# A change to a kernel

A Trainium2 kernel in raw Bass. Each change is traced through the code before it is run; then its result is given, and at the end why.

## The inputs

From the reference program:

~~~python
kernel_name = 'mk_vit_tower_cls_d1_tok_img1024_r4_2d10aa'
~~~

The reference program's inputs, by name, type and shape:

~~~text
x: float32 [8, 256, 64, 2]
cls_tok: float32 [1, 1, 256]
L0_tok_log_dt: float32 [256]
L0_tok_inv_A_real: float32 [256, 64]
L0_tok_A_imag: float32 [256, 64]
L0_tok_B_ri: float32 [256, 64, 2]
L0_attn_W_kqv: float32 [768, 256]
L0_attn_W_proj: float32 [256, 256]
L0_attn_q_norm_w: float32 [16]
L0_attn_k_norm_w: float32 [16]
L0_ffn_ln1_g: float32 [256]
L0_ffn_ln1_b: float32 [256]
L0_ffn_ln2_g: float32 [256]
L0_ffn_ln2_b: float32 [256]
L0_ffn_wq: float32 [256, 256]
L0_ffn_bq: float32 [256]
L0_ffn_wk: float32 [256, 256]
L0_ffn_bk: float32 [256]
L0_ffn_wv: float32 [256, 256]
L0_ffn_bv: float32 [256]
L0_ffn_wo: float32 [256, 256]
L0_ffn_bo: float32 [256]
L0_ffn_gate_w: float32 [256, 8]
L0_ffn_gate_b: float32 [8]
L0_ffn_w1: float32 [8, 256, 1024]
L0_ffn_b1: float32 [8, 1024]
L0_ffn_w2: float32 [8, 1024, 256]
L0_ffn_b2: float32 [8, 256]
~~~

## The kernel

This version passes the check below. Parts that the changes do not touch are left out, as marked.

~~~python
from contextlib import ExitStack
import numpy as np
import concourse.bass as bass
from concourse import mybir
F32 = mybir.dt.float32
BF16 = mybir.dt.bfloat16
I32 = mybir.dt.int32
U32 = mybir.dt.uint32
ALU = mybir.AluOpType
ACT = mybir.ActivationFunctionType
AX = mybir.AxisListType.X
P = 128
B = 8
SEQ = 256
T = SEQ + 1
C = 256
HEADS = 16
D = C // HEADS
NS = 64
KC = C // P
TILES = 2 + B * SEQ // P
PARTS = 6
KS = PARTS * D
# ... lines 24 to 27 left out
SLOT_TILES = 24
SLOTS = SLOT_TILES * P
ROW = 2 * C + 1
NEG = -1.0e30
NO_ROW = 1 << 20
AB, AA = 64, 4
CH = 4
HC = 32
def constants():
# ... lines 37 to 51 left out
    valid = np.ones((P, TILES))
# ... lines 53 to 55 left out
    cols["prefer"] = np.tile(E - np.arange(E), (P, TILES))
    cols["full"] = np.tile(P * np.arange(TILES - 1), (P, E))
    cols["tile_no"] = np.tile(np.repeat(np.arange(SLOT_TILES), E), (P, 1))
    restart = np.ones((P, E, TILES))
# ... lines 60 to 62 left out
    for k, v in cols.items():
        at[k] = (off, v.shape[1])
        off += v.shape[1]
# ... lines 66 to 76 left out
    for k, v in halfs.items():
        atb[k] = (off, v.shape[1])
        off += v.shape[1]
    tableb = np.concatenate(list(halfs.values()), 1).astype(np.float32)
    out_row = np.full((P, TILES), NO_ROW)
    out_row[:B, 0] = np.arange(B) * T
    for b in range(B):
        for j in range(2):
            out_row[:, 2 + 2 * b + j] = b * T + 1 + j * P + p
    return table, at, tableb, atb, out_row.astype(np.int32)
def after(eng, semaphore, value):
    if not (isinstance(value, int) and value <= 0):
        eng.wait_ge(semaphore, value)
def col(x, n=1):
    return slice(x, x + n) if isinstance(x, int) else bass.ds(x, n)
def over(ap, axis, n):
    v = ap.unsqueeze(axis)
    shape = list(v.shape)
    shape[axis] = n
    return v.broadcast_to(shape)
class Layer:
    def __init__(self, name, causal):
        self.name, self.causal = name, causal
# ... lines 100 to 102 left out
def bass_vit_tower(nc, A, out, at, atb, n_table, n_tableb):
    ctx = ExitStack()
    with ctx:
        def sb(name, shape, dt=F32, where=None):
            return (where or ctx).enter_context(nc.sbuf_tensor(name, shape, dt))
        def sem(name):
            return ctx.enter_context(nc.semaphore(name))
# ... lines 110 to 114 left out
        x_seq = nc.dram_tensor("x_seq", [B, SEQ, C], F32, kind="Internal").ap()
        v_cls = [nc.dram_tensor(f"v_cls{n}", [B, C], F32, kind="Internal").ap() for n in range(2)]
        x_sorted = nc.dram_tensor("x_sorted", [SLOTS, ROW], F32, kind="Internal").ap()
        rows = sb("rows", [P, TILES, ROW])
        rows_i = rows[:, :, :].bitcast(I32)
        table = sb("table", [P, n_table])
        w1a = sb("w1a", [P, E, F])
        gate_in = sb("gate_in", [P, KC, E])
        lnv = sb("lnv", [P, 3 * C + E])
        stat3 = sb("stat3", [P, 2, 6])
        mv3 = sb("mv3", [P, 2, 2])
        ve3 = sb("ve3", [P, 2, 1])
        rstd3 = sb("rstd3", [P, 2, 1])
        half = sb("half", [P, 2])
        def tab(name, parts=P):
            o, n = at[name]
            return table[0:parts, o:o + n]
        ident = tab("ident")
        tok = ExitStack()
        zin = sb("zin", [P, 5, P], F32, tok)
        cin = sb("cin", [P, 2, B, P], F32, tok)
        zp = sb("zp", [P, 2, 8, P], F32, tok)
        zn = sb("zn", [P, 6, P], F32, tok)
        hre = [sb(f"hre{n}", [P, HC, AB], F32, tok) for n in range(2)]
        him = [sb(f"him{n}", [P, HC, AB], F32, tok) for n in range(2)]
        gre = [sb(f"gre{n}", [P, HC, AA, B], F32, tok) for n in range(2)]
# ... lines 141 to 148 stand in the diff
        tok.close()
        att = ExitStack()
        tableb = sb("tableb", [P, n_tableb], BF16, att)
        def tabb(name, parts=P):
            o, n = atb[name]
            return tableb[0:parts, o:o + n]
        identb = tabb("identb")
        wqkv = sb("wqkv", [P, KC, 3 * C], F32, att)
        wout = sb("wout", [P, KC, C], F32, att)
        vecs = sb("vecs", [P, 3 * C + 2 * C], F32, att)
        QT = [sb(f"QT{n}", [KS, HEADS, T], BF16, att) for n in range(2)]
        KT = [sb(f"KT{n}", [KS, HEADS, T], BF16, att) for n in range(2)]
        QTc = sb("QTc", [KS, HEADS, B], BF16, att)
        KTc = sb("KTc", [KS, HEADS, B], BF16, att)
        QZ = sb("QZ", [KS, HEADS, 31], BF16, att)
        KZ = sb("KZ", [KS, HEADS, 31], BF16, att)
# ... lines 165 to 170 stand in the diff
        rstd = sb("rstd", [P, 2, 1], F32, att)
        stat2 = sb("stat2", [P, 2, 6], F32, att)
        mv2 = sb("mv2", [P, 2, 2], F32, att)
        ve2 = sb("ve2", [P, 2, 1], F32, att)
# ... lines 175 to 194 stand in the diff
        OTc = sb("OTc", [P, GROUPS, B], F32, att)
# ... lines 196 to 205 stand in the diff
        w2 = sb("w2", [P, E, FC, C], F32, moe)
        b1t = sb("b1t", [P, E, FC], F32, moe)
        b2r = sb("b2r", [P, E, C], F32, moe)
        GP = 3
        gn = [sb(f"gn{n}", [P, 2, C], F32, moe) for n in range(GP)]
        gT = [sb(f"gT{n}", [P, 4, P], F32, moe) for n in range(GP)]
        lg = sb("lg", [P, TILES, E], F32, moe)
        lmax = sb("lmax", [P, TILES], F32, moe)
        lc = sb("lc", [P, TILES, E], F32, moe)
        oh = sb("oh", [P, TILES, E], F32, moe)
        tot = sb("tot", [P, E, TILES], F32, moe)
        cum = sb("cum", [P, E, TILES], F32, moe)
        nt = sb("nt", [P, E], F32, moe)
        big = sb("big", [P, E * (TILES - 1)], F32, moe)
        ct = sb("ct", [P, E], F32, moe)
        base = sb("base", [P, E], F32, moe)
        slotf = sb("slotf", [P, TILES], F32, moe)
        slot = sb("slot", [P, TILES], U32, moe)
        exf = sb("exf", [P, SLOT_TILES, E], F32, moe)
        exr = sb("exr", [P, SLOT_TILES], F32, moe)
        ex = sb("ex", [P, SLOT_TILES], I32, moe)
        XB = 4
        xst = [rows[:, n, :] for n in range(XB)]
        yo = [rows[:, 4 + n // 2, (n % 2) * C:(n % 2 + 1) * C] for n in range(XB)]
        midT = [rows[:, 6 + 2 * n:8 + 2 * n, 0:512].rearrange(
            "p t (k q) -> p t k q", q=P) for n in range(2)]
        w1s = [rows[:, 10 + 4 * n:14 + 4 * n, 0:512] for n in range(2)]
        xT = [sb(f"xT{n}", [P, KC, P], F32, moe) for n in range(2)]
        in_tab = sem("in_tab"); in_z = sem("in_z"); in_cls = sem("in_cls")
        in_ln = sem("in_ln"); in_w1 = sem("in_w1"); in_w2 = sem("in_w2"); in_moe = sem("in_moe"); in_tabb = sem("in_tabb")
        filled = sem("filled"); pad_stored = sem("pad_stored")
# ... lines 237 to 243 stand in the diff
            L = Layer(name, causal)
            L.in_w = sem(name + "_in_w"); L.in_vec = sem(name + "_in_vec"); L.stat = sem(name + "_stat")
            L.mv = sem(name + "_mv"); L.rstd = sem(name + "_rstd"); L.hn = sem(name + "_hn")
            L.hnT_ps = sem(name + "_hnT_ps"); L.hnT = sem(name + "_hnT"); L.kq_ps = sem(name + "_kq_ps")
            L.qk = sem(name + "_qk"); L.v_ps = sem(name + "_v_ps"); L.v = sem(name + "_v"); L.va = sem(name + "_va")
            L.parts = sem(name + "_parts"); L.rest = sem(name + "_rest")
            L.kt_ps = sem(name + "_kt_ps"); L.qt_ps = sem(name + "_qt_ps"); L.kt = sem(name + "_kt")
            L.qt = sem(name + "_qt"); L.cls = sem(name + "_cls"); L.col0 = sem(name + "_col0")
            L.sq_ps = sem(name + "_sq_ps")
            L.mx = sem(name + "_mx"); L.ms = sem(name + "_ms"); L.scq_ps = sem(name + "_scq_ps")
            L.mc = sem(name + "_mc"); L.m3_ps = sem(name + "_m3_ps"); L.m3 = sem(name + "_m3")
            L.sck_ps = sem(name + "_sck_ps"); L.ec = sem(name + "_ec"); L.vb = sem(name + "_vb")
            L.st_ps = sem(name + "_st_ps"); L.exp = sem(name + "_exp"); L.pv = sem(name + "_pv")
            L.ot_raw = sem(name + "_ot_raw"); L.to_ps = sem(name + "_to_ps"); L.on = sem(name + "_on")
            L.onT_ps = sem(name + "_onT_ps"); L.onT = sem(name + "_onT"); L.otc = sem(name + "_otc")
            L.pj_ps = sem(name + "_pj_ps"); L.h = sem(name + "_h"); L.v_out = sem(name + "_v_out")
            L.vc = sem(name + "_vc")
            if causal:
                L.rc = sem(name + "_rc"); L.turn = sem(name + "_turn"); L.root = sem(name + "_root")
            else:
                L.ck_ps = sem(name + "_ck_ps"); L.ck = sem(name + "_ck")
                L.stat_a = sem(name + "_stat_a"); L.mv_a = sem(name + "_mv_a"); L.rstd_a = sem(name + "_rstd_a")
                L.x2 = sem(name + "_x2"); L.hb = sem(name + "_hb")
            layers.append(L)
        r_stat = sem("r_stat"); r_mv = sem("r_mv"); r_rstd = sem("r_rstd")
        r_res = sem("r_res"); r_hn = sem("r_hn"); r_hb = sem("r_hb"); r_gn = sem("r_gn")
        r_gT_ps = sem("r_gT_ps"); r_gT = sem("r_gT"); r_lg_ps = sem("r_lg_ps"); r_lg = sem("r_lg")
        r_step = sem("r_step"); r_cnt_ps = sem("r_cnt_ps"); r_slot = sem("r_slot")
        r_ex = sem("r_ex"); sorted_out = sem("sorted_out")
        m_x = [sem(f"m_x{n}") for n in range(XB)]
        m_xT_ps = sem("m_xT_ps"); m_xT = sem("m_xT"); m_w = sem("m_w")
        m_midT_ps = sem("m_midT_ps"); m_midT = sem("m_midT"); m_y_ps = sem("m_y_ps"); m_yb = sem("m_yb")
        m_yo = sem("m_yo")
        m_out = [sem(f"m_out{n}") for n in range(XB)]
# ... lines 278 to 283 stand in the diff
            sp.dma_start(zin[:, :, :], A["z_in"]).then_inc(in_z, 16)
            sp.dma_start(cin[:, :, :, :], A["c_in"]).then_inc(in_z, 16)
            sp.dma_start(table[:, :], A["table"]).then_inc(in_tab, 16)
            sp.wait_ge(filled, 3)
            for n in range(SLOT_TILES):
                sp.dma_start(x_sorted[n * P:(n + 1) * P, :], pad).then_inc(pad_stored, 16)
            sp.wait_ge(pad_stored, 16 * SLOT_TILES)
            sp.dma_start(rows_i[:, :, 2 * C:ROW], A["out_row"].unsqueeze(2), allow_slow_non_contiguous=True).then_inc(in_cls, 16)
            sp.dma_start(rows[0:B, 0, C:2 * C], A["cls"]).then_inc(in_cls, 16)
            sp.dma_start(lnv[:, :], A["lnv"]).then_inc(in_ln, 16)
# ... lines 294 to 311 stand in the diff
                    sp.wait_ge(layers[0].h, B + 1)
# ... lines 313 to 318 stand in the diff
                sp.dma_start(VC[:, :, :], v_cls[n].rearrange("b (h d) -> h b d", d=D)).then_inc(L.vc, 16)
            L = layers[1]
            sp.wait_ge(L.h, B + 1)
            sp.wait_ge(L.otc, B)
            sp.dma_start(b1t[:, :, :], A["b1t"]).then_inc(in_moe, 16)
            sp.dma_start(b2r[:, :, :], A["b2r"]).then_inc(in_moe, 16)
            for e in range(E):
                sp.dma_start(w1b[:, e, :], A["w1"][e, P:C, :]).then_inc(in_w1, 16)
            for e in range(E):
                sp.dma_start(w2[:, e, :, :], A["w2"][e].rearrange("(k p) f -> p k f", p=P)).then_inc(in_w2, 16)
            sp.wait_ge(sorted_out, 16 * (TILES - 1))
            for n in range(XB):
                sp.dma_start(xst[n], x_sorted[n * P:(n + 1) * P, :]).then_inc(m_x[n], 16)
            with sp.Fori(1, SLOT_TILES // XB) as m:
                for n in range(XB):
                    sp.wait_ge(m_out[n], 16 * m)
                    sp.dma_start(xst[n], x_sorted[bass.ds((XB * m + n) * P, P), :]).then_inc(m_x[n], 16)
        def bank(n):
            return {4: bank4, 5: bank5, 6: bank6, 7: bank7}[n]
        def tile_x(c, j):
            return rows[:, col(2 * c + j), C:2 * C].rearrange("p o f -> p (o f)")
        def tile_n(c, j):
            return rows[:, col(2 * c + j), 0:C].rearrange("p o f -> p (o f)")
# ... lines 342 to 347 left out
        def score_t_ps(L, h, i):
            if L.causal:
                return psT[:, h % 4, i * SEQ:i * SEQ + SEQ - i * P]
            return psT[:, 2 * (h % 2) + i, 0:T]
        def weights(L, h, i):
            if L.causal:
                return PT[h % NPT][:, :, :].rearrange("p i q -> p (i q)")[:, i * SEQ:i * SEQ + SEQ - i * P]
            return PT[h % NPT][:, i, 0:T]
        def expert_tiles(eng, one):
            for n in range(XB):
                one(eng, 0, n)
            with eng.Fori(1, SLOT_TILES // XB - 1) as m:
                for n in range(XB):
                    one(eng, m, n)
            for n in range(XB):
                one(eng, SLOT_TILES // XB - 1, n)
        def expert_of(eng, s):
            return eng.value_load(ex[0:1, col(s)], min_val=0, max_val=E - 1)
# ... lines 366 to 385 left out
        def pe_stacks(pe, L, c, steps=range(4)):
            for s in steps:
                j, h0 = s // 2, 8 * (s % 2)
                for q, (st, ps, out_sem, used) in enumerate(((KSt, bank5, L.kt_ps, L.kt), (QSt, bank6, L.qt_ps, L.qt))):
# ... lines 390 to 395 left out
                    for n in range(8):
                        mm = pe.transpose(pv[0:KS, n * P:(n + 1) * P],
                                          st[:, j, h0 + n, :, :].rearrange("p a d -> p (a d)"), identb)
                    mm.then_inc(out_sem, 1)
        def pe_scores(pe, L, c, buf, h):
# ... lines 401 to 404 left out
            for j in range(2):
                if h >= 2 and j == 0:
                    pe.wait_ge(L.mx, 32 * (c - 1) + 2 * (h - 1))
                keys = slice(0, 1 + (j + 1) * P) if L.causal else slice(1, T)
# ... lines 409 to 422 left out
        def pe_class_queries(pe, L, c, buf):
            pe.wait_ge(L.mx, 32 * c)
            n = 1 if L.causal else T
# ... lines 426 to 429 left out
        def pe_turn_maxima(pe, L, c):
            pe.wait_ge(L.ms, 4 * c)
            pv = bank6[:, :].bitcast(BF16)
            for j in range(2):
                mm = pe.transpose(pv[0:KS, j * P:(j + 1) * P], MS[:, j, :, :].rearrange("p a h -> p (a h)"), identb)
            mm.then_inc(L.m3_ps, 1)
        def pe_class_keys(pe, L, c, buf):
# ... lines 437 to 439 left out
            for h in range(HEADS):
                pe.matmul(bank7[0:HEADS, 0:T], KZ[:, h, HEADS - 1 - h:2 * HEADS - 1 - h], QT[buf][:, h, :],
                          start=(h == 0), stop=False)
            pe.matmul(bank7[0:HEADS, 0:T], tabb("selc", KS), M3[buf][:, :], start=False, stop=True).then_inc(L.sck_ps, 1)
        def pe_scores_t(pe, L, c, buf, h):
            n = HEADS * (c - 1) + h
            after(pe, L.exp, n - 3 if L.causal else n - 1)
            for i in range(2):
                ps = score_t_ps(L, h, i)
                q0 = q_from(L, i)
                pe.matmul(ps, KT[buf][:, h, 1 + i * P:1 + (i + 1) * P], QT[buf][:, h, q0:T],
# ... lines 451 to 454 left out
                mm = pe.matmul(ps, tabb("sel", KS)[:, h * P:(h + 1) * P], M3[buf][:, q0:T],
                               start=False, stop=True, skip_group_check=True)
            mm.then_inc(L.st_ps, 1)
        def pe_values(pe, L, c, buf, g):
# ... lines 459 to 463 left out
            pe.matmul(bank4[:, 0:T], VB[:, 4 * g:4 * g + 4, :].rearrange("p h d -> p (h d)"), EC[:, :],
                      start=True, stop=False, skip_group_check=True)
            pe.wait_ge(L.exp, HEADS * (c - 1) + 4 * g + 4)
            for i in range(2):
                q0 = q_from(L, i)
                for k in range(4):
                    h = 4 * g + k
                    mm = pe.matmul(bank4[32 * k:32 * k + 32, q0:T], VA[buf][:, i, h, :], weights(L, h, i),
# ... lines 472 to 503 left out
        def pe_round(pe, L, k, buf, value=True, score=True, front=True, back=True):
            if value:
                pe.wait_ge(L.v, min(k + 2, B + 1) if isinstance(k, int) else k + 2)
# ... lines 507 to 562 left out
        def rounds(eng, L, one):
            one(eng, L, 0, 0, value=False, back=False)
            one(eng, L, 1, 1, back=False)
            with eng.Fori(0, 2) as m:
                one(eng, L, 2 * m + 2, 0)
                one(eng, L, 2 * m + 3, 1)
            one(eng, L, 6, 0)
            one(eng, L, 7, 1, front=False)
            one(eng, L, 8, 0, front=False, score=False)
            one(eng, L, 9, 1, front=False, score=False, value=False)
# ... lines 573 to 592 left out
        def pe_routing(pe):
            pe.wait_ge(in_ln, 32)
            with pe.Fori(0, TILES // 2 // GP) as m:
# ... lines 596 to 612 left out
            pe.matmul(bank5[:, 0:TILES * E], tab("before"), flat, start=True, stop=True)
            pe.matmul(bank6[:, 0:TILES * E], tab("ones"), flat, start=True, stop=True).then_inc(r_cnt_ps, 1)
# ... lines 615 to 639 left out
        def pe_expert_tile(pe, m, n):
            s = XB * m + n
            if not (isinstance(s, int) and s == SLOT_TILES - 1):
                pe_sorted_turn(pe, m + (n + 1) // XB, (n + 1) % XB)
            pe_hidden(pe, s, n)
            if not (isinstance(s, int) and s == 0):
                pe_result(pe, s - 1, (n - 1) % XB)
        def pe_experts(pe):
# ... lines 648 to 653 left out
            pe_result(pe, SLOT_TILES - 1, XB - 1)
# ... lines 655 to 662 left out
                if j == 0:
                    after(act, L.turn, 14 * c)
                act.activation(qk[:, j, :], bank7[:, :], ACT.Copy).then_inc(L.qk, 1)
        def act_v(act, L, c):
            if L.causal:
                act.wait_ge(L.v_ps, c + 1)
                after(act, L.va, c)
                if isinstance(c, int) and c == 1:
                    act.wait_ge(L.v_out, 16)
                act.activation(vt[:, :, :].rearrange("p j f -> p (j f)"), bank7[:, :], ACT.Copy).then_inc(L.v, 1)
        def act_square(act, L, c):
            if L.causal:
                act.wait_ge(L.turn, 14 * c + 3)
                act.activation(yb[:, :, :], ya[:, :, :], ACT.Square).then_inc(L.root, 1)
        def act_root(act, L, c):
            if L.causal:
                act.wait_ge(L.turn, 14 * c + 5)
                act.activation(root0[:, :], msq[:, :], ACT.Ln).then_inc(L.root, 1)
                act.wait_ge(L.root, 3 * c + 2)
                act.activation(root0[:, :], root0[:, :], ACT.Exp, scale=-0.5).then_inc(L.root, 1)
        def act_high(act, L, c, kq):
            if kq == 0:
                act.wait_ge(L.turn if L.causal else L.qk, 14 * c + 14 if L.causal else 2 * c + 2)
                after(act, L.kt_ps, 4 * c)
                after(act, L.qt_ps, 4 * c)
            st = (KSt, QSt)[kq]
            act.activation(st[:, :, :, 0, :], heads_of(ya if L.causal else qk, kq), ACT.Copy).then_inc(L.parts, 1)
        def act_mid(act, L, c, kq):
            st = (KSt, QSt)[kq]
            act.wait_ge(L.rest, 8 * c + kq + 1)
            act.activation(st[:, :, :, 3 if kq == 0 else 1, :], heads_of(yb, kq), ACT.Copy).then_inc(L.parts, 1)
        def act_stacks(act, L, c, buf, steps=range(4)):
            for s in steps:
                j, h0 = s // 2, 8 * (s % 2)
                act.wait_ge(L.kt_ps, 4 * c + s + 1)
                if s == 0:
                    after(act, L.st_ps, HEADS * (c - 2))
                    if isinstance(c, int) and c == 2:
                        act.wait_ge(L.cls, 2)
                act.activation(KT[buf][:, h0:h0 + 8, 1 + j * P:1 + (j + 1) * P],
                               bank5[:, :].bitcast(BF16)[0:KS, :].rearrange("p (h q) -> p h q", q=P),
                               ACT.Copy).then_inc(L.kt, 1)
        def act_maxima(act, L, c, buf):
            act.wait_ge(L.m3_ps, c)
            after(act, L.st_ps, HEADS * (c - 2))
            act.activation(M3[buf][:, 1:T], bank6[:, :].bitcast(BF16)[0:KS, 0:SEQ], ACT.Copy).then_inc(L.m3, 1)
        def act_exp(act, L, c, h):
            n = HEADS * (c - 1) + h
            act.wait_ge(L.st_ps, n + 1)
# ... lines 712 to 715 left out
            else:
                e = act.activation(PT[h % NPT][:, :, :], psT[:, 2 * (h % 2):2 * (h % 2) + 2, 0:T], ACT.Exp)
            e.then_inc(L.exp, 1)
        def act_out(act, L, c, g):
# ... lines 720 to 722 left out
            act.activation(OT[:, g, :], bank4[:, 0:T], ACT.Copy).then_inc(L.ot_raw, 1)
# ... lines 724 to 739 left out
        def act_round(act, L, k, buf, value=True, score=True, front=True, back=True):
            if value:
                act.wait_ge(L.sck_ps, k)
                after(act, L.pv, GROUPS * (k - 1))
                act.activation(EC[0:HEADS, :], bank7[0:HEADS, 0:T], ACT.Exp).then_inc(L.ec, 1)
# ... lines 745 to 793 left out
        def tok_operands(q, kind, width, k):
# ... lines 795 to 797 left out
            if kind == "g0":
# ... lines 799 to 801 left out
                return x, y, o, lambda t: t[:, 0:B * HC].rearrange("p (c j g) -> p c j g", c=B, j=4)
            zz = lambda n: pick(zn[:, k, :] if n == 2 else zp[:, n, k, :])
            if kind in ("g1", "g2"):
                w = B if kind == "g1" else 2 * B
# ... lines 806 to 810 left out
            else:
                w = width
# ... lines 813 to 817 left out
            return x, y, o, lambda t: t[:, 0:HC * w].rearrange("p (j g b) -> p j g b", j=4, g=8)
# ... lines 819 to 851 left out
        def dve_v(dve, L, c):
            if not L.causal:
                dve.wait_ge(L.v_ps, c + 1)
                after(dve, L.va, c)
                if isinstance(c, int) and c == 1:
                    dve.wait_ge(L.v_out, 16)
                dve.tensor_tensor(vt[:, :, :], bank7[:, :].rearrange("p (j f) -> p j f", j=2),
                                  over(vecs[:, 2 * C:3 * C], 1, 2), ALU.add).then_inc(L.v, 1)
        def rope_table(name, c, d0, d1):
            first = 0 if isinstance(c, int) and c == 0 else 1
# ... lines 862 to 872 left out
        def dve_squares(dve, L, c):
            if L.causal:
# ... lines 875 to 877 left out
                dve.tensor_scalar(msq[:, :], ss[:, :], 1.0 / D, 1e-18, ALU.mult, ALU.max).then_inc(L.turn, 1)
        def dve_scale(dve, L, c):
            if L.causal:
                k = 14 * c
                dve.wait_ge(L.root, 3 * c + 3)
                dve.tensor_tensor(tmp[:, :], root0[:, :], root0[:, :], ALU.mult).then_inc(L.turn, 1)
                dve.wait_ge(L.turn, k + 6)
                dve.tensor_tensor(tmp[:, :], tmp[:, :], msq[:, :], ALU.mult).then_inc(L.turn, 1)
                dve.wait_ge(L.turn, k + 7)
                dve.tensor_scalar(tmp[:, :], tmp[:, :], -0.5, 1.5, ALU.mult, ALU.add).then_inc(L.turn, 1)
                dve.wait_ge(L.turn, k + 8)
                dve.tensor_tensor(tmp[:, :], tmp[:, :], root0[:, :], ALU.mult).then_inc(L.turn, 1)
                dve.wait_ge(L.turn, k + 9)
                dve.scalar_tensor_tensor(tmp[:, :], ss[:, :], 1.0 / D, tmp[:, :], ALU.mult, ALU.mult).then_inc(L.turn, 1)
                dve.wait_ge(L.turn, k + 10)
                dve.tensor_scalar(tmp[:, :], tmp[:, :], 1e-6, None, ALU.add).then_inc(L.turn, 1)
                dve.wait_ge(L.turn, k + 11)
                dve.reciprocal(ss[:, :], tmp[:, :]).then_inc(L.turn, 1)
# ... lines 896 to 917 left out
        def dve_stacks(dve, L, c, buf, steps=range(4)):
            for s in steps:
                j, h0 = s // 2, 8 * (s % 2)
                dve.wait_ge(L.qt_ps, 4 * c + s + 1)
                if s == 0:
                    after(dve, L.st_ps, HEADS * (c - 2))
                    if isinstance(c, int) and c == 2:
                        dve.wait_ge(L.cls, 2)
                dve.tensor_copy(QT[buf][:, h0:h0 + 8, 1 + j * P:1 + (j + 1) * P],
                                bank6[:, :].bitcast(BF16)[0:KS, :].rearrange("p (h q) -> p h q", q=P)).then_inc(L.qt, 1)
        def dve_max(dve, L, c, h):
            dve.wait_ge(L.sq_ps, 32 * (c - 1) + 2 * h + 2)
            if L.causal:
                for j in range(2):
                    dve.tensor_reduce(NM[:, j, h:h + 1], score_ps(L, h, j), AX, ALU.max, negate=True).then_inc(L.mx, 1)
            else:
                dve.tensor_reduce(NM[:, :, h:h + 1], bank(5 + h % 2)[:, :].rearrange("p (j q) -> p j q", j=2),
                                  AX, ALU.max, negate=True).then_inc(L.mx, 2)
        def dve_maxima(dve, L, c):
            dve.wait_ge(L.mx, 32 * c)
            after(dve, L.m3_ps, c - 1)
            if not L.causal:
                dve.wait_ge(L.ck_ps, c)
                dve.scalar_tensor_tensor(NM[:, :, :], bank7[:, 0:2 * HEADS].rearrange("p (j h) -> p j h", j=2), -1.0,
                                         NM[:, :, :], ALU.mult, ALU.min).then_inc(L.ck, 1)
                dve.wait_ge(L.ck, c)
            ms = [MS[:, :, k, 0:HEADS] for k in range(3)]
            dve.tensor_copy(ms[0], NM[:, :, :]).then_inc(L.ms, 1)
            dve.wait_ge(L.ms, 4 * (c - 1) + 1)
            dve.tensor_tensor(NR[:, :, :], NM[:, :, :], ms[0], ALU.subtract).then_inc(L.ms, 1)
            dve.wait_ge(L.ms, 4 * (c - 1) + 2)
            dve.tensor_copy(ms[1], NR[:, :, :]).then_inc(L.ms, 1)
            dve.wait_ge(L.ms, 4 * (c - 1) + 3)
            dve.tensor_tensor(ms[2], NR[:, :, :], ms[1], ALU.subtract).then_inc(L.ms, 1)
        def dve_class_maxima(dve, L, c, buf):
            n = 1 if L.causal else T
# ... lines 954 to 956 left out
            dve.tensor_reduce(NMC[:, :], bank5[0:HEADS, 0:n], AX, ALU.max, negate=True).then_inc(L.mc, 1)
            dve.wait_ge(L.mc, k + 1)
            dve.tensor_copy(M3[buf][0:HEADS, 0:1], NMC[:, :]).then_inc(L.mc, 1)
            dve.wait_ge(L.mc, k + 2)
            dve.tensor_tensor(NRC[:, :], NMC[:, :], M3[buf][0:HEADS, 0:1], ALU.subtract).then_inc(L.mc, 1)
            dve.wait_ge(L.mc, k + 3)
            dve.tensor_copy(MC[:, :], NRC[:, :]).then_inc(L.mc, 1)
            dve.wait_ge(L.mc, k + 4)
            dve.tensor_copy(M3[buf][32:32 + HEADS, 0:1], MC[:, :]).then_inc(L.mc, 1)
            dve.tensor_tensor(M3[buf][64:64 + HEADS, 0:1], NRC[:, :], MC[:, :], ALU.subtract).then_inc(L.mc, 1)
        def dve_out(dve, L, c, j, parts=P):
# ... lines 968 to 976 left out
        def dve_add(dve, L, c):
            o = C if L.causal else 0
            dve.wait_ge(L.pj_ps, c)
            t = rows[:, col(2 * c, 2), o:o + C]
            dve.tensor_tensor(t, t, bank7[:, :].rearrange("p (j f) -> p j f", j=2), ALU.add).then_inc(L.h, 1)
        def dve_second(dve, L, n):
            if not L.causal:
                c = 0 if isinstance(n, int) and n == B else n + 1
                dve.wait_ge(r_res, 2 * n + 1)
                dve_norm_stats(dve, n, lambda j: tile_n(c, j), stat3, mv3, r_stat, r_mv)
        def dve_second_out(dve, L, n):
            if not L.causal:
                c = 0 if isinstance(n, int) and n == B else n + 1
# ... lines 990 to 1007 left out
        def dve_round(dve, L, k, buf, value=True, score=True, front=True, back=True):
# ... lines 1009 to 1029 left out
                    dve_squares(dve, L, k + 2)
                if front and h == L.s_square + 3:
                    dve_scale(dve, L, k + 2)
                if back and h == L.s_out + 5:
                    dve_add(dve, L, k - 1)
                if back and h == 9:
                    dve_second(dve, L, k - 2)
                if back and h == 12:
                    dve_second_out(dve, L, k - 2)
                if score and h == 13:
                    dve_maxima(dve, L, k + 1)
                if score and h == 14:
                    dve_class_maxima(dve, L, k + 1, 1 - buf)
                if front and h in (L.s_high + 1, L.s_high + 2):
                    dve_rest(dve, L, k + 2, h - L.s_high - 1)
                if front and h == 15:
                    dve_low(dve, L, k + 2)
        def dve_attention(dve, L):
            dve.wait_ge(L.in_vec, 16)
            if not L.causal:
                dve.wait_ge(L.in_w, 32)
                dve.tensor_scalar(wqkv[:, :, C:2 * C], wqkv[:, :, C:2 * C], D ** -0.5, None, ALU.mult).then_inc(cleared, 1)
# ... lines 1052 to 1057 stand in the diff
            dve.wait_ge(L.pj_ps, B + 1)
            o = C if L.causal else 0
            dve.tensor_tensor(rows[0:B, 0, o:o + C], rows[0:B, 0, o:o + C], bank7[0:B, 0:C], ALU.add).then_inc(L.h, 1)
            dve.wait_ge(L.h, B + 1)
            dve_second(dve, L, B)
            dve_second_out(dve, L, B)
        def dve_routing(dve):
            with dve.Fori(0, TILES // 2 // GP) as m:
                for n in range(GP):
                    dve.wait_ge(r_lg_ps, GP * m + n + 1)
                    dve.tensor_tensor(lg[:, bass.ds(2 * (GP * m + n), 2), :], psT[:, n, 0:2 * E].rearrange("p (j e) -> p j e", e=E),
                                      over(lnv[:, 3 * C:3 * C + E], 1, 2), ALU.add).then_inc(r_lg, 1)
            n_r = [0]
            def step(ins):
                ins.then_inc(r_step, 1)
                n_r[0] += 1
                dve.wait_ge(r_step, n_r[0])
            dve.wait_ge(r_lg, TILES // 2)
            step(dve.tensor_reduce(lmax[:, :], lg[:, :, :], AX, ALU.max))
            step(dve.tensor_tensor(lc[:, :, :], lg[:, :, :], over(lmax[:, :], 2, E), ALU.is_equal))
            step(dve.tensor_tensor(lc[:, :, :], lc[:, :, :], tab("prefer").rearrange("p (t e) -> p t e", e=E), ALU.mult))
            step(dve.tensor_reduce(lmax[:, :], lc[:, :, :], AX, ALU.max))
# ... lines 1080 to 1083 left out
            step(dve.tensor_copy(tot[:, :, :], bank6[:, 0:TILES * E].rearrange("p (t e) -> p e t", e=E)))
# ... lines 1085 to 1087 left out
            step(dve.tensor_tensor(bigv, over(cum[:, :, TILES - 1], 2, TILES - 1),
# ... lines 1089 to 1094 left out
            step(dve.tensor_tensor(tot[:, :, :], tot[:, :, :], over(base[:, :], 2, TILES), ALU.add))
            step(dve.tensor_tensor(lc[:, :, :], bank5[:, 0:TILES * E].rearrange("p (t e) -> p t e", e=E),
# ... lines 1097 to 1100 left out
            step(dve.tensor_tensor(exf[:, :, :], over(ct[:, :], 1, SLOT_TILES),
# ... lines 1102 to 1112 left out
        def dve_expert_tile(dve, m, n):
# ... lines 1114 to 1121 left out
            if not (isinstance(s, int) and s == 0):
                dve_result(dve, s - 1, (n - 1) % XB)
        def dve_experts(dve):
            dve.wait_ge(in_moe, 32)
            expert_tiles(dve, dve_expert_tile)
            dve_result(dve, SLOT_TILES - 1, XB - 1)
# ... lines 1128 to 1157 left out
        def pool_values(pool, L, c, buf):
# ... lines 1159 to 1161 left out
            pool.tensor_copy(VA[buf][:, :, :, 0:D], by_head(vt)).then_inc(L.va, 1)
# ... lines 1163 to 1169 left out
        def pool_second(pool, L, n):
            if not L.causal:
                c = 0 if isinstance(n, int) and n == B else n + 1
                pool.wait_ge(L.h, n + 1)
                settle(pool)
                n2, x2 = rows[:, col(2 * c, 2), 0:C], rows[:, col(2 * c, 2), C:2 * C]
# ... lines 1176 to 1195 left out
        def pool_round(pool, L, k, buf, value=True, score=True, front=True, back=True):
# ... lines 1197 to 1232 left out
        def pool_scatter(pool):
            pool.wait_ge(r_slot, 1)
            pool.wait_ge(r_res, TILES)
            pool.wait_ge(in_cls, 32)
            pool.wait_ge(pad_stored, 16 * SLOT_TILES)
            for t in range(TILES):
                if t != 1:
                    n = B if t == 0 else P
                    pool.indirect_dma_start(out=x_sorted, out_offset=bass.IndirectOffsetOnAxis(ap=slot[0:n, t:t + 1], axis=0),
                                            in_=rows[0:n, t, :], in_offset=None).then_inc(sorted_out, 16)
            with pool.Fori(0, SLOT_TILES // XB) as m:
                for n in range(XB):
                    pool.wait_ge(m_yo, XB * m + n + 1)
                    settle(pool)
                    pool.indirect_dma_start(
                        out=out.rearrange("b t f -> (b t) f"),
                        out_offset=bass.IndirectOffsetOnAxis(ap=xst[n].bitcast(U32)[:, 2 * C:ROW], axis=0),
                        in_=yo[n], in_offset=None, bounds_check=B * T - 1, oob_is_err=False,
                    ).then_inc(m_out[n], 16)
            for n in range(XB):
                pool.wait_ge(m_out[n], 16 * (SLOT_TILES // XB))
        @block.tensor
        def _(pe):
            pe.wait_ge(in_tab, 16)
            for q in range(CH):
                pe.wait_ge(z_done, q + 1)
                pe.wait_ge(zi_done, q + 1)
                for n in range(2):
                    ps = bank5 if n == 0 else bank6
                    if q:
                        pe.wait_ge(x_sb, 2 * (q - 1) + n + 1)
                    v = ps[:, :].rearrange("p (g b) -> p g b", b=AB)
                    lo, hi = n * 64, n * 64 + 64
                    for g in range(8):
                        for part, (gg, hh) in enumerate(((gre, hre), (gim, him))):
                            for j in range(4):
                                r = 8 * j + g
                                mm = pe.matmul(v[32 * j:32 * j + 32, g, :],
                                               gg[q % 2][lo:hi, r, :, :].rearrange("p a c -> p (a c)"),
                                               hh[q % 2][lo:hi, r, :], start=(part == 0), stop=(part == 1),
                                               skip_group_check=True)
                    mm.then_inc(x_ps, 1)
            for L in layers:
                pe_attention(pe, L)
            pe_routing(pe)
            pe_experts(pe)
        @block.scalar
        def _(act):
            act.wait_ge(in_z, 32)
            act.activation(zt[:, 0:2, :], zin[:, 0:2, :], ACT.Exp).then_inc(exp_in, 1)
            for q in range(CH):
                for n in range(2):
# ... lines 1285 to 1290 stand in the diff
            with act.Fori(0, TILES // 2 // GP) as m:
                for n in range(GP):
                    act.activation(gn[n][:, :, :], rows[:, bass.ds(2 * (GP * m + n), 2), 0:C], ACT.Copy).then_inc(r_gn, 1)
                for n in range(GP):
                    act.wait_ge(r_gT_ps, GP * m + n + 1)
                    act.activation(gT[n][:, :, :].rearrange("p k q -> p (k q)"), bank(5 + n)[:, :], ACT.Copy).then_inc(r_gT, 1)
            act.wait_ge(r_ex, 1)
            act.wait_ge(in_w1, 32 * E)
            act.wait_ge(sorted_out, 16 * (TILES - 1))
            expert_tiles(act, act_expert_tile)
        @block.vector
        def _(dve):
            dve.memset(rows[:, 0:2, 0:2 * C], 0.0).then_inc(filled, 1)
            n_z = [0]
            def z(ins):
                ins.then_inc(z_step, 1)
                n_z[0] += 1
                dve.wait_ge(z_step, n_z[0])
            dve.wait_ge(exp_in, 1)
            dt, ea = zt[:, 0, :], zt[:, 1, :]
            ur, ui, den, num = (zt[:, k, :] for k in (2, 3, 4, 5))
            a, b = zt[:, 6, :], zt[:, 7, :]
# ... lines 1313 to 1317 left out
            z(dve.tensor_tensor(a, a, b, ALU.add))
            z(dve.tensor_scalar(num, a, -1.0, 1.0, ALU.mult, ALU.add))
            z(dve.tensor_scalar(den, ur, -1.0, 1.0, ALU.mult, ALU.add))
            z(dve.tensor_tensor(den, den, den, ALU.mult))
            z(dve.tensor_tensor(den, den, b, ALU.add))
            z(dve.reciprocal(den, den))
            z(dve.tensor_tensor(zr, num, den, ALU.mult))
            z(dve.scalar_tensor_tensor(zi, ui, 2.0, den, ALU.mult, ALU.mult))
            for k in range(8):
                zr, zi = zp[:, 0, k, :], zp[:, 1, k, :]
                if k:
                    pr, pi = zp[:, 0, k - 1, :], zp[:, 1, k - 1, :]
                    z(dve.tensor_tensor(a, pr, pr, ALU.mult))
                    z(dve.tensor_tensor(b, pi, pi, ALU.mult))
                    z(dve.tensor_tensor(zr, a, b, ALU.subtract))
                    z(dve.scalar_tensor_tensor(zi, pr, 2.0, pi, ALU.mult, ALU.mult))
                if k < 6:
                    z(dve.tensor_scalar(zn[:, k, :], zi, -1.0, None, ALU.mult))
            for n in range(2):
                dve.memset(hre[n][:, :, 0:1], 1.0).then_inc(h_one, 1)
            z(dve.tensor_scalar(zin[:, 3:5, :], zin[:, 3:5, :], 2.0, None, ALU.mult))
            n_d = 0
# ... lines 1340 to 1364 stand in the diff
            for n in range(2):
                dve.memset(M3[n][:, :], 0.0).then_inc(cleared, 1)
                dve.memset(VA[n][:, :, :, :], 0.0).then_inc(cleared, 1)
            dve.memset(VB[:, :, :], 0.0).then_inc(cleared, 1)
            dve.memset(QZ[:, :, :], 0.0).then_inc(cleared, 1)
            dve.memset(KZ[:, :, :], 0.0).then_inc(cleared, 1)
            dve.wait_ge(cleared, 9)
            for n in range(2):
# ... lines 1373 to 1379 stand in the diff
            dve_routing(dve)
            dve_experts(dve)
        @block.gpsimd
        def _(pool):
            pool.memset(pad[:, 0:2 * C], 0.0).then_inc(filled, 1)
            pool.memset(rows_i[:, 2, 2 * C:ROW], NO_ROW).then_inc(filled, 1)
            for n in range(2):
                pool.memset(him[n][:, :, 0:1], 0.0).then_inc(h_one, 1)
            pool.wait_ge(h_one, 4)
            n = 0
# ... lines 1390 to 1404 stand in the diff
            for L in layers:
                pool_attention(pool, L)
            pool_scatter(pool)
def kernel(**inputs):
    import concourse.bacc as _bacc
    import ml_dtypes
    from concourse.bass_utils import run_bass_kernel_spmd as _run
    a = {k: np.ascontiguousarray(v) for k, v in inputs.items()}
    def by_state(x):
        return x.reshape(2, P, NS).transpose(0, 2, 1).reshape(P, P)
    def rep(x):
        return np.broadcast_to(x.reshape(1, -1), (P, x.size))
    table, at, tableb, atb, out_row = constants()
    log_dt = np.broadcast_to(a["L0_tok_log_dt"][:, None], (2 * P, NS))
    b_ri, c_ri = a["L0_tok_B_ri"], a["x"]
    f = lambda k: a["L0_ffn_" + k]
    ker = dict(
        table=table, tableb=tableb.astype(ml_dtypes.bfloat16), out_row=out_row,
        z_in=np.stack([by_state(x) for x in (log_dt, a["L0_tok_inv_A_real"], a["L0_tok_A_imag"], b_ri[..., 0], b_ri[..., 1])], 1),
        c_in=np.stack([np.stack([by_state(c_ri[b, :, :, k]) for b in range(B)], 1) for k in range(2)], 1),
        cls=np.broadcast_to(a["cls_tok"].reshape(1, C), (B, C)),
        wqkv=np.stack([a["L0_attn_W_kqv"].T, np.concatenate([f("wk"), f("wq"), f("wv")], 1)]),
        wout=np.stack([a["L0_attn_W_proj"].T, f("wo")]),
# ... lines 1428 to 1438 left out
    for k, v in ker.items():
        arrays["in_" + k] = np.ascontiguousarray(v)
        args[k] = nc.dram_tensor("in_" + k, v.shape, mybir.dt.from_np(v.dtype), kind="ExternalInput").ap()
    out = nc.dram_tensor("out", (B, T, C), F32, kind="ExternalOutput").ap()
    bass_vit_tower(nc, args, out, at, atb, table.shape[1], tableb.shape[1])
    r = _run(nc, [arrays], core_ids=[0])
    return r.results[0]["out"]
~~~

## The check

Each version is built for the chip and then run in the instruction-level simulator with its race detector on. The run must end, and the outputs must be finite and agree with the reference within bounds. A version can fail by a data race, a semaphore race, a deadlock, NaN or inf, wrong values, a read of memory that it has not written, or a refusal by the build. The simulator fills memory that was never written with NaN and refuses most reads of bytes that still belong to an earlier tile.

## Change 1, to the kernel above

~~~diff
--- before.py
+++ after.py
@@ -141,8 +141,9 @@
         gim = [sb(f"gim{n}", [P, HC, AA, B], F32, tok) for n in range(2)]
         t1 = sb("t1", [P, HC * 32], F32, tok)
         t2 = sb("t2", [P, HC * 32], F32, tok)
-        t3 = sb("t3", [P, HC * 32], F32, tok)
+        t3 = [sb(f"t3{n}", [P, HC * 32], F32, tok) for n in range(2)]
         t4 = sb("t4", [P, HC * 32], F32, tok)
+        sb("gap", [P, 512], F32, tok)
         xs_sb = sb("xs_sb", [P, 2, CH, 8, AB], F32, tok)
         zt = t1[:, :].rearrange("p (k r) -> p k r", k=8)
         pad = rows[:, 2, :]
@@ -165,6 +166,14 @@
         VA = [sb(f"VA{n}", [P, 2, HEADS, 32], F32, att) for n in range(2)]
         VC = sb("VC", [HEADS, B, D], F32, att)
         VB = sb("VB", [P, HEADS, 32], F32, att)
+        NM = sb("NM", [P, 2, HEADS], F32, att)
+        NR = sb("NR", [P, 2, HEADS], F32, att)
+        MS = sb("MS", [P, 2, 3, 32], BF16, att)
+        NMC = sb("NMC", [HEADS, 1], F32, att)
+        NRC = sb("NRC", [HEADS, 1], F32, att)
+        MC = sb("MC", [HEADS, 1], BF16, att)
+        M3 = [sb(f"M3{n}", [KS, T], BF16, att) for n in range(2)]
+        EC = sb("EC", [P, T], F32, att)
         stat = sb("stat", [P, 2, 6], F32, att)
         mv = sb("mv", [P, 2, 2], F32, att)
         ve = sb("ve", [P, 2, 1], F32, att)
@@ -175,20 +184,16 @@
         rstd2 = sb("rstd2", [P, 2, 1], F32, att)
         hn = sb("hn", [P, 2, C], F32, att)
         hnT = sb("hnT", [P, 4, P], F32, att)
+        vt = sb("vt", [P, 2, C], F32, att)
         qk = sb("qk", [P, 2, 2 * C], F32, att)
         ya = sb("ya", [P, 2, 2 * C], F32, att)
         yb = sb("yb", [P, 2, 2 * C], F32, att)
         ss = sb("ss", [P, 64], F32, att)
+        msq = sb("msq", [P, 64], F32, att)
+        root0 = sb("root0", [P, 64], F32, att)
+        tmp = sb("tmp", [P, 64], F32, att)
         KSt = sb("KSt", [P, 2, HEADS, PARTS, D], BF16, att)
         QSt = sb("QSt", [P, 2, HEADS, PARTS, D], BF16, att)
-        NM = sb("NM", [P, 2, HEADS], F32, att)
-        NR = sb("NR", [P, 2, HEADS], F32, att)
-        MS = sb("MS", [P, 2, 3, 32], BF16, att)
-        NMC = sb("NMC", [HEADS, 1], F32, att)
-        NRC = sb("NRC", [HEADS, 1], F32, att)
-        MC = sb("MC", [HEADS, 1], BF16, att)
-        M3 = [sb(f"M3{n}", [KS, T], BF16, att) for n in range(2)]
-        EC = sb("EC", [P, T], F32, att)
         NPT = 8
         PT = [sb(f"PT{n}", [P, 2, T], F32, att) for n in range(NPT)]
         OT = sb("OT", [P, GROUPS, T], F32, att)
@@ -196,10 +201,6 @@
         RZ = sb("RZ", [P, HEADS], F32, att)
         ON = sb("ON", [P, 2, C], F32, att)
         ONT = sb("ONT", [P, 4, P], F32, att)
-        vt = sb("vt", [P, 2, C], F32, att)
-        msq = sb("msq", [P, 64], F32, att)
-        root0 = sb("root0", [P, 64], F32, att)
-        tmp = sb("tmp", [P, 64], F32, att)
         att.close()
         moe = ctx
         w1b = sb("w1b", [P, E, F], F32, moe)
@@ -237,7 +238,7 @@
         exp_in = sem("exp_in"); z_step = sem("z_step")
         h_one = sem("h_one")
         dve_step = sem("dve_step"); pool_step = sem("pool_step")
-        x_ps = sem("x_ps"); x_sb = sem("x_sb"); x_stored = sem("x_stored"); x_loaded = sem("x_loaded")
+        x_ps = sem("x_ps"); x_sb = sem("x_sb"); x_stored = [sem(f"x_stored{n}") for n in range(2)]; x_loaded = sem("x_loaded")
         cleared = sem("cleared"); z_done = sem("z_done"); zi_done = sem("zi_done")
         layers = []
         for name, causal in (("a", True), ("b", False)):
@@ -278,6 +279,19 @@
         passed = sem("passed")
         def settle(eng):
             eng.sem_inc(passed, 1)
+        def store_rows(eng, n):
+            eng.wait_ge(x_sb, 2 * CH - 1 + n)
+            for j in range(4):
+                for a in range(AA):
+                    lane = 32 * j + B * a
+                    eng.dma_start(
+                        x_seq[:, n * P + 32 * j:n * P + 32 * (j + 1), a * AB:(a + 1) * AB],
+                        xs_sb[lane:lane + B, n, :, :, :].rearrange("c q g b -> c (q g) b"),
+                    ).then_inc(x_stored[n], 16)
+        def load_rows(eng, n):
+            eng.wait_ge(x_stored[n], 16 * 4 * AA)
+            eng.dma_start(rows[:, 2:TILES, C:2 * C].rearrange("p (c j) f -> p c j f", j=2)[:, :, n, :],
+                          x_seq[:, n * P:(n + 1) * P, :].rearrange("c p f -> p c f")).then_inc(x_loaded, 16)
         block = ctx.enter_context(nc.Block())
         @block.sync
         def _(sp):
@@ -294,18 +308,8 @@
             sp.dma_start(gate_in[:, :, :], A["gate_w"].rearrange("(k p) e -> p k e", p=P)).then_inc(in_ln, 16)
             for e in range(E):
                 sp.dma_start(w1a[:, e, :], A["w1"][e, 0:P, :]).then_inc(in_w1, 16)
-            for n in range(2):
-                sp.wait_ge(x_sb, 2 * CH)
-                for j in range(4):
-                    for a in range(AA):
-                        lane = 32 * j + B * a
-                        sp.dma_start(
-                            x_seq[:, n * P + 32 * j:n * P + 32 * (j + 1), a * AB:(a + 1) * AB],
-                            xs_sb[lane:lane + B, n, :, :, :].rearrange("c q g b -> c (q g) b"),
-                        ).then_inc(x_stored, 16)
-            sp.wait_ge(x_stored, 16 * 2 * 4 * AA)
-            sp.dma_start(rows[:, 2:TILES, C:2 * C], x_seq.rearrange("c (j p) f -> p (c j) f", p=P)).then_inc(x_loaded, 16)
-            sp.wait_ge(pad_stored, 16 * SLOT_TILES)
+            sp.wait_ge(z_done, CH)
+            sp.wait_ge(zi_done, CH)
             sp.dma_start(tableb[:, :], A["tableb"]).then_inc(in_tabb, 16)
             for n, L in enumerate(layers):
                 if n:
@@ -313,6 +317,9 @@
                 sp.dma_start(wqkv[:, :, :], A["wqkv"][n].rearrange("(k p) f -> p k f", p=P)).then_inc(L.in_w, 16)
                 sp.dma_start(wout[:, :, :], A["wout"][n].rearrange("(k p) f -> p k f", p=P)).then_inc(L.in_w, 16)
                 sp.dma_start(vecs[:, :], A["vecs"][n]).then_inc(L.in_vec, 16)
+                if n == 0:
+                    store_rows(sp, 0)
+                    load_rows(sp, 0)
                 sp.wait_ge(L.v, 1)
                 sp.dma_start(v_cls[n].rearrange("b (h d) -> b h d", d=D), vt[0:B, 0, :].rearrange("p (h d) -> p h d", d=D)).then_inc(L.v_out, 16)
                 sp.wait_ge(L.v_out, 16)
@@ -1052,6 +1059,8 @@
             dve.tensor_scalar(vecs[:, C:2 * C], vecs[:, C:2 * C], D ** -0.5, None, ALU.mult).then_inc(cleared, 1)
             dve.wait_ge(cleared, 13 if L.causal else 15)
             for c in range(2):
+                if c == 1 and L.causal:
+                    dve.wait_ge(x_loaded, 32)
                 dve_front(dve, L, c)
             rounds(dve, L, dve_round)
             dve_out(dve, L, B + 1, 0, parts=B)
@@ -1285,6 +1294,8 @@
                     act.wait_ge(x_ps, 2 * q + n + 1)
                     act.activation(xs_sb[:, n, q, :, :].rearrange("p g b -> p (g b)"),
                                    (bank5 if n == 0 else bank6)[:, :], ACT.Copy).then_inc(x_sb, 1)
+            store_rows(act, 1)
+            load_rows(act, 1)
             for L in layers:
                 act_attention(act, L)
             act.wait_ge(r_hb, TILES)
@@ -1340,25 +1351,26 @@
             for q in range(CH):
                 for kind, width, k in tok_steps():
                     n = n_d + 1
-                    if n > 1:
-                        dve.wait_ge(pool_step, 2 * (n - 1))
+                    if n > 2:
+                        dve.wait_ge(pool_step, 2 * (n - 2))
                     if kind == "g0" and q >= 2:
                         dve.wait_ge(x_ps, 2 * (q - 1))
                     (xr, xi), (yr, yi), (o_r, o_i), shape = tok_operands(q, kind, width, k)
-                    u1, u2, u3 = (shape(t) for t in (t1, t2, t3))
+                    u1, u2, u3 = (shape(t) for t in (t1, t2, t3[n % 2]))
                     dve.tensor_tensor(u3, xr, yi, ALU.mult).then_inc(dve_step, 1)
                     dve.tensor_tensor(u1, xr, yr, ALU.mult).then_inc(z_step, 1)
+                    if n > 1:
+                        dve.wait_ge(pool_step, 2 * (n - 1))
                     dve.tensor_tensor(u2, xi, yi, ALU.mult).then_inc(z_step, 1)
                     n_z[0] += 2
                     dve.wait_ge(z_step, n_z[0])
-                    if kind == "h" and width == 32 and True:
+                    if kind == "h" and width == 32:
                         dve.tensor_tensor(o_r, u1, u2, ALU.subtract).then_inc(z_done, 1)
                         dve.wait_ge(z_done, q + 1)
                     else:
                         z(dve.tensor_tensor(o_r, u1, u2, ALU.subtract))
                     n_d = n
-            dve.wait_ge(x_sb, 2 * CH)
-            dve.wait_ge(x_stored, 16 * 2 * 4 * AA)
+            dve.wait_ge(x_ps, 2 * CH)
             dve.wait_ge(pad_stored, 16 * SLOT_TILES)
             dve.memset(MS[:, :, :, :], 0.0).then_inc(cleared, 1)
             dve.memset(EC[:, :], 0.0).then_inc(cleared, 1)
@@ -1373,7 +1385,6 @@
                 dve.memset(VA[n][:, :, :, D:D + 1], 1.0).then_inc(cleared, 1)
             dve.tensor_copy(VB[0:HEADS, :, D:D + 1], tab("ident")[0:HEADS, 0:HEADS].unsqueeze(2)).then_inc(cleared, 1)
             dve.wait_ge(cleared, 12)
-            dve.wait_ge(x_loaded, 16)
             dve.wait_ge(in_cls, 32)
             for L in layers:
                 dve_attention(dve, L)
@@ -1390,15 +1401,17 @@
             for q in range(CH):
                 for kind, width, k in tok_steps():
                     n += 1
-                    pool.wait_ge(dve_step, n)
                     (xr, xi), (yr, yi), (o_r, o_i), shape = tok_operands(q, kind, width, k)
-                    u3, u4 = shape(t3), shape(t4)
+                    u3, u4 = shape(t3[n % 2]), shape(t4)
                     if n > 1:
                         pool.wait_ge(pool_step, 2 * (n - 1))
+                    else:
+                        pool.wait_ge(dve_step, 1)
                     if kind == "g0" and q >= 2:
                         pool.wait_ge(x_ps, 2 * (q - 1))
                     pool.tensor_tensor(u4, xi, yr, ALU.mult).then_inc(pool_step, 1)
                     pool.wait_ge(pool_step, 2 * n - 1)
+                    pool.wait_ge(dve_step, n)
                     pool.tensor_tensor(o_i, u3, u4, ALU.add).then_inc(pool_step, 1)
                 pool.wait_ge(pool_step, 2 * n)
                 pool.sem_inc(zi_done, 1)
~~~

### Trace

1. Hunks in order.
   - `t3` becomes two buffers. A `gap` of 512 F32 is placed before `xs_sb`.
   - NM..EC, `vt`, `msq`, `root0` and `tmp` move earlier in the `att` stack.
   - `x_stored` becomes two semaphores.
   - `store_rows` and `load_rows` are new helpers.
   - SP waits `z_done`/`zi_done`, loads the weights, then stores and loads half 0.
   - DVE waits `x_loaded` 32 before front c=1 of layer a.
   - ACT stores and loads half 1.
   - The DVE and Pool token loops use `t3[n % 2]` with later waits.
   - DVE's setup waits `x_ps` 8 instead of `x_sb` and `x_stored`, and its `x_loaded` 16 wait goes.

2. Token loop. DVE step n writes `t3[n % 2]` after `pool_step >= 2 * (n - 2)`. At n=3 that is 2, so Pool step 1 has finished reading `t3[1]`. At n=1 and n=2 the buffers are fresh. Pool waits `dve_step` n before `o_i` reads u3. Can u1 be overwritten too early? `z_step` at the end of the previous step covers its readers.

3. Does DVE read Pool output before the moved wait? `u3` and `u1` read xr, yi and yr, and only `u2` reads xi, after `pool_step 2 * (n - 1)`. The visible part of `tok_operands` gives z powers through `zz`; the exact choice of y is left out. If y is such a power, it is settled before the first `dve_step`. Outside the `g0` steps, Pool's early `u4` reads its own xi plus yr, with `pool_step 2 * (n - 1)` ahead. No fault shows here.

4. SP's early weight load. `tableb`, `wqkv`, `wout` and `vecs` lie over the start of `tok`. Table columns visible in use: identb 128, sel 16*128 = 2048, selc at least 16, so at least 2192 columns, 4384 B. The four end at 4384+6144+2048+5120 = 17696 with that minimum. `zin`, `cin`, `zp` end at 2560+8192+8192 = 18944 and `zn` at 22016. Their readers are DVE and Pool, finished at `z_done` 4 and `zi_done` 4. PE operands start at 22016, so a matmul still running is untouched.

5. Store semaphores. `store_rows(eng, n)` waits `x_sb` 7 for n=0 and 8 for n=1. ACT's copies increment it as q=3,n=0 → 7 and q=3,n=1 → 8. Each half has 16 DMAs, so 256 is the full count of its own semaphore, and both halves write disjoint rows of `x_seq`. `x_loaded` reaches 32 only with both loads landed, which meets the DMA completion rule the Trainium skill gives (DMA page: only the full count means that data landed). Row 2 was the source of the pad stores; SP passed `pad_stored` earlier and half 1 writes odd tiles only. These close.

6. DVE setup memsets. MS, M3, EC, VA, VB, QZ and KZ now lie under `gim` or lower. `x_ps` 8 implies PE finished its operands and, through `z_done` and `zi_done`, that the elementwise steps finished. With `x_sb` and `x_stored` no longer awaited, the only live `tok` tile is `xs_sb`. The question is which `att` buffers lie on it.

7. Offset of `xs_sb` from the start of `tok`:
   - zin 2560, cin 8192, zp 8192, zn 3072 → 22016.
   - hre and him 4*8192 → 54784.
   - gre and gim 4*4096 → 71168.
   - t1, t2 → 79360; t3 two → 87552; t4 → 91648; gap 2048 → 93696.
   - `xs_sb` is 16384 B: half 0 at 93696..101888, half 1 at 101888..110080.

8. `att` in its new order, from the same start, `tableb` at its minimum 4384:
   - up to vecs 17696; QT and KT 4*8224 → 50592; QTc, KTc, QZ, KZ 2496 → 53088.
   - VA 8192 → 61280; VC 512, VB 2048 → 63840.
   - NM, NR, MS 640 → 64480; three small tiles, at least 10 → 64490; M3 1028, EC 1028 → 66546.
   - the stat tiles, 80 each for two sets, → 66706.
   - hn, hnT, vt 3*2048 → 72850; qk, ya, yb 3*4096 → 85138; four 256 B tiles → 86162.
   - KSt 6144 → 92306; QSt 6144 → 98450.
   Padding or further table columns only move these upward. KSt clears 93696, which the gap buys; QSt, at about 92306..98450, covers about 4750 B of half 0 of `xs_sb`. PT follows it on both halves.

9. Who first writes QSt? `act_high` with kq=1: `act.activation(st[:, :, :, 0, :], ...)` where `st = (KSt, QSt)[kq]`. At c=0 its waits are `L.turn >= 14`, inherited from kq=0, with `kt_ps` and `qt_ps` skipped at zero. The turn count comes from the c=0 front on DVE and Pool, which the diff deliberately lets run first: `if c == 1 and L.causal: dve.wait_ge(x_loaded, 32)` guards only c=1.

10. Who still reads those bytes? SP's `store_rows(sp, 0)` reads `xs_sb[lane:lane + B, 0, ...]` by DMA. Could an earlier wait order it before ACT's QSt write? ACT's own waits: its copies, then `x_stored[1] >= 256` for half 1. That semaphore counts ACT's DMAs only. The Trainium skill's DMA page says nothing orders DMAs across engines except completion semaphores, so half 1 finishing says nothing of half 0.

11. Other routes from `x_stored[0]`: SP waits it in `load_rows(sp, 0)`, then issues the load incrementing `x_loaded`, then waits `L.v` 1 and starts `v_out`. `L.in_w` and `L.in_vec` are issued before the stores, so they carry no order. `v_out` is awaited in `act_v` only at c == 1. `x_loaded` is awaited only at front c=1. The bodies of `dve_front` and ACT's prologue are left out, but `dve_rest` and `dve_low` are front stages, so QSt of c=0 belongs with the first front, before the new wait. The printed lines leave QSt's c=0 write unordered with half 0's store.

12. PT and OT lie on `xs_sb` too, yet the first score round needs c=1 data, after `x_loaded` 32. PSUM: DVE's dropped `x_sb` wait leaves hnT's bank in question, since PE may start c=0 transposes while ACT copies bank6; the bank is in left-out lines, so nothing is claimed.

13. Weighing: semaphore counts, `t3` and the weight overlay hold. The one finding is the QSt overlay on half 0 of `xs_sb`: an SP DMA read against ACT writes, with no wait between on any printed path. A slow class-token front may hide it in the values, but a race detector is expected to report it. Hidden lines leave some chance of an unseen order. The forecast is a data race.

Verdict before the run: it fails with a data race (chance of passing: 27 in 100).

### Result

The version failed with a data race.

~~~text
RaceCondition: Single-core race (core 0)
WRITE(QSt) without proper synchronization with prior op READ(xs_sb) that updates x_stored0 to 16, but this WRITE only waited on x_stored0 >= 0. The prior op is SDMA packets on HWDGE queue of SP (qSPDynamicHW) engines 0,1,2,3,4,5,6,7 (#43 on engine 0).
Prior Instruction I-100 :  SP DMACopy wait:S[x_sb]>=7 out=[dt.float32@x_seq_set:[[65536, 8], [256, 32], [1, 64]]] in=[dt.float32@xs_sb_set:[[4096, 8], [64, 32], [1, 64]]] queue=qSPDynamicHW mode=Copy oob_is_err=True cce_op=AluOpType.bypass single_packet=False ant_dge_precooked=True  update:S[x_stored0]+=16
Current Instruction I-7331 : ACT Activation out=[dt.bfloat16@QSt_set:[[3072, 128], [96, 32], [1, 16]]] in=[dt.float32@ya_set+256:[[1024, 128], [512, 2], [1, 256]], 0, 1, 0] func=ActivationFunctionType.Copy  update:S[a_parts]++1
~~~

## Trying a fix

Steps 8 to 11 found it: I-7331 is ACT's c=0 write of QSt, I-100 SP's first half-0 store from `xs_sb`. ACT waited `x_stored0 >= 0`; 16 such stores need 256. One ACT wait holds whatever the left-out table width; a larger `gap` would not.

~~~diff
--- before.py
+++ after.py
@@ -1297,4 +1297,5 @@
             store_rows(act, 1)
             load_rows(act, 1)
+            act.wait_ge(x_stored[0], 16 * 4 * AA)
             for L in layers:
                 act_attention(act, L)
~~~

All 16 half-0 stores then land before ACT's first attention instruction. They need only `x_sb` 7, already raised by ACT, so no cycle appears. Half 1 is covered inside `load_rows(act, 1)`; PT and OT are likely covered by DVE's `x_loaded` 32. The remaining risk is a later fault in left-out lines, such as another engine's first write over `xs_sb`. A pass is likely. Chance of passing: 82 in 100.

The patched version passed the check.

The run confirms that one wait orders the half-0 stores before ACT's attention; the patched version was not run on a chip. It cures the fault but also holds ACT's class-token copies ahead of `QSt`. `act_high` is another place. "They need only `x_sb` 7" is false: SP first waits for `z_done`, `zi_done` and `pad_stored`. "PT and OT" is false of OT, which lies past `xs_sb`. "likely" there rests on left-out lines.

## Why change 1 failed

The rule, from the simulator's race detector, is that a tile may be written over an older one only when the write is ordered after every earlier access to those bytes, a DMA's read included; the DMA page says that only the full count means that a DMA's data has landed. Before the change, DVE's waits on `x_stored` and `x_loaded` stood before all attention. Under change 1 a chip has no such order either, so a late store could write `QSt` bytes into `x_seq`; not run.

The trace in hindsight. Steps 7 to 11 decided it; the 93696 and 92306..98450 sums recount. Step 12 is false in "PT and OT lie on `xs_sb` too": PT takes 8*2056 = 16448 B, from 98450 to 114898 at least, past the end of `xs_sb` at 110080, so OT lies beyond it. Step 4 is false in "Their readers are DVE and Pool": ACT also reads `zin`, in its first Exp, before `exp_in`. Step 2 is false for one step in each chunk: after the h step of width 32 it is `dve.wait_ge(z_done, q + 1)`, not `z_step`, that covers the readers of u1. Steps 3, 9, 11 and 12 rested on left-out lines. The message settles steps 9 and 11; the passing run of the patched version, which keeps the token loop and the DVE `x_ps` wait, settles step 3 and the bank question of step 12 for the simulator.

To carry over. When a change moves a wait from before all work to before the second tile, lay old and new buffers out in bytes and check each first-tile write, on every engine, against every access to the old buffer that may still be in flight, a DMA's read included.
